# A change to a kernel

A Trainium2 kernel in raw Bass. Each change is traced through the code before it is run; then its result is given, and at the end why.

## The inputs

From the reference program:

~~~python
kernel_name = 'mk_decoder_postln_d2_seqx_r4_0ffa7b'
~~~

The reference program's inputs, by name, type and shape:

~~~text
x: float32 [4, 512, 512]
ctx_1024: float32 [4, 512, 256]
L0_attn_input_ln_w: float32 [512]
L0_attn_w_in: float32 [2048, 512]
L0_attn_conv_w: float32 [1024, 1, 4]
L0_attn_conv_b: float32 [1024]
L0_attn_w_x: float32 [160, 1024]
L0_attn_dt_ln_w: float32 [128]
L0_attn_b_ln_w: float32 [16]
L0_attn_c_ln_w: float32 [16]
L0_attn_w_dt: float32 [1024, 128]
L0_attn_b_dt: float32 [1024]
L0_attn_A_log: float32 [1024, 16]
L0_attn_D_skip: float32 [1024]
L0_attn_w_out: float32 [512, 1024]
L0_attn_pre_ff_ln_w: float32 [512]
L0_attn_w_gate: float32 [1408, 512]
L0_attn_w_up: float32 [1408, 512]
L0_attn_w_down: float32 [512, 1408]
L0_xattn_in_proj_w: float32 [512, 256]
L0_xattn_conv_w: float32 [512, 4]
L0_xattn_conv_b: float32 [512]
L0_xattn_x_proj_w: float32 [48, 512]
L0_xattn_dt_proj_w: float32 [512, 16]
L0_xattn_dt_proj_b: float32 [512]
L0_xattn_A_log: float32 [512, 16]
L0_xattn_D: float32 [512]
L0_ffn_gate_weight: float32 [8, 512]
L0_ffn_w_gate: float32 [8, 352, 512]
L0_ffn_w_up: float32 [8, 352, 512]
L0_ffn_w_down: float32 [8, 512, 352]
L0_ffn_sw_gate: float32 [704, 512]
L0_ffn_sw_up: float32 [704, 512]
L0_ffn_sw_down: float32 [512, 704]
L1_attn_w_norm: float32 [512]
L1_attn_w_qkv: float32 [512, 6144]
L1_attn_w_out: float32 [2048, 512]
L1_attn_pm: float32 [2, 32, 16, 64]
L1_xattn_Wq: float32 [128, 256]
L1_xattn_bq: float32 [128]
L1_xattn_Wk: float32 [128, 256]
L1_xattn_bk: float32 [128]
L1_ffn_router_weight: float32 [64, 512]
L1_ffn_router_bias: float32 [64]
L1_ffn_expert_bias: float32 [64, 512]
~~~

## The kernel

This version passes the check below. Parts that the changes do not touch are left out, as marked.

~~~python
import concourse.bass as bass
from concourse import mybir
from contextlib import ExitStack
P = 128
SEQS, TOK, HID = 4, 512, 512
KC = HID // P
TT = TOK // P
DI, NST, RANK, TAPS = 1024, 16, 128, 4
UC = DI // P
CTX, DIB, RANKB = 256, 512, 16
CC = CTX // P
ROWSB = 64
FF = 1408
FA = FF // P
EXP, FE, FS = 8, 352, 704
SHARED = -(-FS // P)
ROUTED = EXP * FE // P
FC = SHARED + ROUTED
TOPK = 2
NBLK = (TOPK * TOK + EXP * (P - 1)) // P
FB = [(i, min(P, FE - i)) for i in range(0, FE, P)]
HIDMAX = FA
HEADS, DH, SEG = 32, 64, 4
FOLDS = HEADS * DH // P
EXR = 64
NSLOT, SLOT = 5, 1024
NHB = 3
BC = 2 * NST
HOP, SLACK, LOAD = 0.15, 0.4, 4.5
EPS, EPS_LN = 1e-6, 1e-5
EPS_SEG = 1.1920929e-07
NEG = -3.0e38
_PACK = [("in_ln", KC), ("pre_ln", KC), ("conv_bA", UC), ("conv_wA", UC * TAPS), ("dt_bA", UC),
# ... lines 34 to 38 left out
COL = {}
PACK = 0
# ... lines 41 to 43 left out
UNITS = 3 * SEQS
PER = {"c_mm": 4, "c_up": 4, "c_conv": 4, "c_u": 4, "c_th": 4, "c_tr": 1, "c_tn": 1, "c_bc": 2,
# ... lines 46 to 49 left out
       "v": 4, "lv": 7, "vpart": 4, "down": 20, "gt": FA + SHARED, "gu": FA + SHARED, "th": FA + SHARED, "sg": FA + SHARED,
       "hid": FA + SHARED, "bx": NBLK, "xe_b": NBLK, "bg": 4 * NBLK, "bth": NBLK, "bsg": NBLK, "bhid": NBLK, "bt": NBLK, "te_b": NBLK,
       "bd": 2 * NBLK, "ye_b": NBLK, "msk": 1, "rank": 1, "pos": 1, "eid": 1, "scat": 16 * TOPK * TT, "gath0": 16 * TT, "gath1": 16 * TT,
       "cy": TT, "cz": TT, "nat": 5, "gz": TT, "g1": TT, "g2": TT, "route": 2, "rt": 21, "ft": 9, "rexp": 1,
       "qk": 2, "qk_sb": 2, "en": TT, "en_max": TT, "en_exp": TT, "en_t": TT, "att": TT,
       "en_rec": TT, "en_sc": TT, "score": 1, "sg_s": 5, "sg_p": 1, "seg_exp": 1, "att_t": 1, "att_sb": 1, "fexp": 1, "wm": 2,
       "wt_t": 1, "wt": 1, "xs": TT, "bn": 2, "y": TT, "res_t": 1}
def banks(b):
    return 4 if b else 2
def span(t, k):
    return (0, FA) if t == "ffn_down" else (0, SHARED)
def plan():
    nodes = {}
    def put(rank, task, engine, us, *after):
        nodes[task, engine] = (rank, us, [a if len(a) == 3 else a + (0,) for a in after if a])
    def chain(rank, task, parts, *after):
        for engine, us in parts:
            put(rank, task, engine, us, *after)
            after = ((task, engine),)
        return after[0]
# ... lines 70 to 101 left out
    for b in range(SEQS):
# ... lines 103 to 109 left out
        chain(60, ("c_bc", b, 0), [("pe", 3.6), ("dve", 2.1)], (("c_th", b, 3), "dve"),
              (("sb", NST * (3 * b - 2) - 1, 0), "dve") if b else None)
        put(20, ("hx_load", b, 0), "act", 0.1, (("p_mm", b - 1, 2 * UC - 1), "pe") if b else None)
        for k in range(KC):
            chain(20, ("p_sq", b, k), [("act", 0.6), ("pe", 0.9)], (("hx_load", b, 0), "act", 6),
                  (("p_sq", b, k - 2), "pe") if k >= 2 else None, (("c_bc", min(b, 1), 0), "dve"),
                  (("p_th", b - 1, UC - 1), "dve") if b else None, (("p_bs", b - 1, 0), "dve") if b else None)
        at = chain(20, ("p_nrm", b, 0), [("act", 2.7), ("dve", 2.9)], (("p_sq", b, KC - 1), "pe"))
        for n in range(UC):
            put(20, ("p_mm", b, n), "pe", 3.6, at, (("p_ev", b, n - banks(b)), "dve") if n >= banks(b) else None,
                (("p_mm", b, n - 1), "pe") if n else None, (("folded", 0, 0), "dve") if b == 1 else None,
                (("p_gz", b - 1, 2 * UC - 4 + n), "dve") if b > 1 and n < 4 else None)
            chain(20, ("p_ev", b, n), [("act", 0.75), ("dve", 2.6)], (("p_mm", b, n), "pe"),
                  (("p_ev", b, n - 1), "act") if n else None,
                  (("p_bb", b - 1, 1), "pe") if b > 1 else None, (("u_out", b - 1, n // 4), "act", 9) if b > 1 else None)
            chain(20, ("p_th", b, n), [("act", 0.6), ("dve", 0.7)], (("p_ev", b, n), "dve"))
            if b and n % 4 == 3:
                put(20, ("u_out", b, n // 4), "act", 0.1, (("p_th", b, n), "dve"))
        put(20, ("p_bc", b, 0), "pe", 3.6, (("p_th", b, UC - 1), "dve"))
        at = chain(20, ("p_bc", b, 1), [("pe", 3.6), ("act", 0.6)], (("p_bc", b, 0), "pe"))
        at = chain(20, ("p_bt", b, 0), [("pe", 0.9), ("act", 2.7), ("dve", 0.75)], at)
        put(20, ("p_bb", b, 0), "pe", 3.6, at)
# ... lines 132 to 135 left out
        for n in range(UC, 2 * UC):
            free = ("p_gz", b, n - banks(b)) if n >= UC + banks(b) else ("p_ev", b, n - banks(b)) if b else ("p_bs", b, 0)
            put(35, ("p_mm", b, n), "pe", 3.6, (free, "dve"), (("p_mm", b, n - 1), "pe"))
            chain(35, ("p_gz", b, n), [("act", 0.6), ("dve", 0.7)], (("p_mm", b, n), "pe"),
                  (("z_out", b - 1, (n - UC) // 4), "act", 9) if b > 1 else None,
                  (("p_gz", b, n - 1), "act") if n > UC else None)
# ... lines 142 to 149 left out
    for k in range(FOLDS):
        put(70, ("fold", 0, k), "pe", 2.8, (("p_gz", 0, 2 * UC - 1), "dve"), (("fold", 0, k - 1), "pe") if k else None)
    put(70, ("folded", 0, 0), "dve", 1.5, (("fold", 0, FOLDS - 1), "pe"))
    for b in range(SEQS):
        at = (("xmix", b - 1, TT - 1), "pe") if b else (("folded", 0, 0), "dve")
# ... lines 155 to 169 left out
        def hidden(kind, chunks, at, us):
            for c in chunks:
                wait = []
                if c - 2 >= chunks[0]:
                    wait.append(((kind + "_ev", b, c - 2), "dve"))
                if kind == "ffn" and b and c < 2:
                    wait.append((("bias_d", b - 1, 0), "dve"))
                put(30, (kind + "_mm", b, c), "pe", 3.6, at, *wait)
                put(30, (kind + "_mu", b, c), "pe", 3.6, ((kind + "_mm", b, c), "pe"))
                at = ((kind + "_mu", b, c), "pe")
                chain(30, (kind + "_ev", b, c), [("act", 0.6), ("dve", us)], ((kind + "_mm", b, c), "pe"),
                      (("c_bc", 1, 0), "dve") if kind == "ffn" and b == c == 0 else None,
                      (("bias_y", b - 1, 0), "dve", 4) if kind == "ffn" and b and c < 2 else None)
                nodes[(kind + "_ev", b, c), "dve"][2].append(at + (0,))
        def blocks(at):
            for j in range(NBLK):
                def first(n, lag=0):
                    put(30, ("bx", b, n), "pe", 1.5, (("bt", b, n - 2), "act") if n >= 2 else (("exp_ev", b, SHARED - 2 + n), "dve"),
                        (("scat", b, 0), "pool", 4.5) if n < 2 else None)
                    put(30, ("bx", b, n), "act", 0.65, (("bx", b, n), "pe"), (("bg", b, 4 * n - 5), "pe") if n >= 2 else None)
                def gates(n, ks):
                    for k in ks:
                        put(30, ("bg", b, 4 * n + k), "pe", 1.35, (("bg", b, 4 * n + k - 1), "pe") if k else (("bx", b, n), "act"),
                            (("bd", b, 2 * n - 3), "act") if n >= 2 and k == 0 else None)
                    if 3 in ks:
                        chain(30, ("bh", b, n), [("act", 0.55), ("dve", 1.1)], (("bg", b, 4 * n + 3), "pe"),
                              (("bt", b, n - 2), "pe") if n >= 2 else None)
                if j == 0:
                    first(0)
                    first(1)
                    gates(0, range(4))
                if j + 1 < NBLK:
                    gates(j + 1, (0, 1))
                put(30, ("bt", b, j), "pe", 1.2, (("bh", b, j), "dve"))
                put(30, ("bt", b, j), "act", 0.55, (("bt", b, j), "pe"), (("bd", b, 2 * j - 3), "pe") if j >= 2 else None)
                if j + 1 < NBLK:
                    gates(j + 1, (2, 3))
                if j + 2 < NBLK:
                    first(j + 2)
                put(30, ("bd", b, 2 * j), "pe", 1.85, (("bt", b, j), "act"))
                put(30, ("bd", b, 2 * j + 1), "pe", 0.95, (("bd", b, 2 * j), "pe"))
                put(30, ("bd", b, 2 * j + 1), "act", 0.75, (("bd", b, 2 * j + 1), "pe"))
            put(30, ("gath", b, 0), "pool", 8, (("bd", b, 2 * NBLK - 1), "act", 4))
            return ("bd", b, 2 * NBLK - 1), "act"
        def downs(kind, lo, hi, *after):
            for k in range(lo, hi):
                put(30, (kind + "_down", b, k), "pe", 3.6, ((kind + "_ev", b, hi - 1), "dve"),
                    ((kind + "_down", b, k - 1), "pe") if k > lo else None, *after)
            put(30, (kind + "_down", b, k), "dve", 2.9, ((kind + "_down", b, k), "pe"))
            return (kind + "_down", b, k), "dve"
        def norm(n, at, us):
            chain(30, ("ln", b, n), [("dve", us + 0.3), ("act", 5.6)], at)
            if n:
                chain(30, ("ln_t", b, n), [("pe", 3.6), ("act", 2.4)], (("ln", b, n), "act", -0.6))
            return ("ln_t" if n else "ln", b, n), "act"
# ... lines 225 to 265 left out
def lender(task):
    t, b, n = task
    if t in ("p_mm", "mix") and n % 2 == 0:
        return t, b, n + 1
    if t in ("p_bc", "p_bb") and n == 0:
        return t, b, 1
    if t == "att_qk" and n == 0:
# ... lines 273 to 277 left out
    if t in ("ffn_down", "exp_down") and (n - span(t, n)[0]) % 2 == 0:
        return t, b, min(n + 1, span(t, n)[1] - 1)
    return task if t in ("c_bc", "fold", "bg", "bd") else None
def schedule():
    nodes = plan()
    spot = {k: i for i, k in enumerate(nodes)}
    left = {k: len(v[2]) for k, v in nodes.items()}
    users = {}
    for k, (_, _, after) in nodes.items():
        for t, e, _ in after:
            users.setdefault((t, e), []).append(k)
    ready = {"pe": [], "act": [], "dve": [], "pool": []}
    for k in nodes:
        if not left[k]:
            ready[k[1]].append((0.0, k))
    free = dict.fromkeys(ready, 0.0)
    end, lent = {}, []
    order = {e: [] for e in ready}
    def start(x):
        at, (task, engine) = x
        if engine == "pe" and lender(task) and len(lent) >= NSLOT:
            at = max(at, end.get((lent[-NSLOT], "pe"), 1e9) + LOAD)
        return max(at, free[engine])
    while any(ready.values()):
        best = {e: min(start(x) for x in r) for e, r in ready.items() if r}
        engine = min(best, key=lambda e: best[e])
        limit = best[engine] + SLACK
        pick = min((x for x in ready[engine] if start(x) <= limit), key=lambda x: (nodes[x[1]][0], spot[x[1]]))
        begin, k = start(pick), pick[1]
        ready[engine].remove(pick)
        if engine == "pe" and lender(k[0]):
            lent.append(lender(k[0]))
        end[k] = free[engine] = begin + nodes[k][1]
        order[engine].append(k[0])
        for u in users.get(k, ()):
            left[u] -= 1
            if not left[u]:
                ready[u[1]].append((max(end[t, e] + lag + HOP for t, e, lag in nodes[u][2]), u))
    return order
SIGNALS = (
# ... lines 318 to 321 left out
    ["h_stat", "h_mm", "h_tr", "h_tstat", "h_bstat", "h_dtm", "b_row", "c_row",
     "h_sq", "h_ln", "h_rstd", "h_up", "h_th", "h_bsq", "dt_abs", "dt_exp", "dt_log", "da",
     "h_xn", "h_tap", "h_conv", "h_u", "h_gz", "h_tn", "h_bcf", "h_bc", "dt_one", "dt_sum", "dt_res", "delta",
     "dbu", "scan", "hc", "skip", "h_done", "firsts", "acc"] +
    ["mm", "gt", "gu", "fold", "folded", "down", "stat", "nat", "res_t", "route", "bx", "bg", "bt", "bd", "rank", "qk", "en", "en_t", "score",
     "att_t", "wt_t",
     "sq", "ln", "rstd", "th", "rexp", "qk_sb", "en_exp", "seg_exp", "att_sb", "fexp", "xs",
     "x1", "xn", "sg", "hid", "xe_b", "bth", "bsg", "bhid", "te_b", "ye_b", "msk", "pos", "eid", "scat", "gath0", "gath1", "cy", "cz",
     "count", "relay", "xb0", "xb1", "yst0", "yst1", "v", "lv", "vpart", "xe", "bst", "shift", "nrm", "gz", "g1", "g2", "rt", "en_max",
     "en_rec", "en_sc", "sg_s", "sg_p", "ft", "wm", "wt", "bn", "y", "resid", "att"])
def build(nc, pack, w_in, w_x, w_bc, w_dt, x_in_w, x_proj_w, x_dt_w, w_out, w_fgu, w_fdn, w_egu, w_edn,
          w_qk, ebias, w_qo, pm, xT, ctxT, out):
    f32, f32r, u32 = mybir.dt.float32, mybir.dt.float32r, mybir.dt.uint32
    ALU, ACT, AX = mybir.AluOpType, mybir.ActivationFunctionType, mybir.AxisListType
    with ExitStack() as ctx:
        def sb(name, shape, dt=f32):
            return ctx.enter_context(nc.sbuf_tensor(name, shape, dt))
        s = {n: ctx.enter_context(nc.semaphore(n)) for n in SIGNALS}
        every = range(min(x.num for x in s.values()), max(x.num for x in s.values()) + 1)
        ps = ctx.enter_context(nc.psum_tensor("ps", [P, 8, 512], f32))
        pk = sb("pk", [P, PACK])
# ... lines 343 to 363 left out
        X = sb("X", [P, KC, TOK])
        V = sb("V", [P, KC, TOK])
        T1 = sb("T1", [P, KC, TOK])
        T2 = sb("T2", [P, KC, TOK])
        R = sb("R", [P, TOK])
        hid = sb("hid", [P, HIDMAX, TOK])
        sm = sb("sm", [P, 76])
        egu = nc.dram_tensor("egu", [EXP, KC, P, 2 * FE], f32).ap()
        xrows = nc.dram_tensor("xrows", [NBLK * P, HID], f32).ap()
        yrows = nc.dram_tensor("yrows", [NBLK * P, HID], f32).ap()
        su = nc.dram_tensor("su", [SEQS, 2, P, 4 * TOK], f32).ap()
        sz = nc.dram_tensor("sz", [SEQS, 2, P, 4 * TOK], f32).ap()
        st = nc.dram_tensor("st", [SEQS, P, TOK], f32).ap()
        sr = nc.dram_tensor("sr", [SEQS, 2 * BC, TOK], f32).ap()
        edn = w_edn.rearrange("c p m -> (c p) m")
        def c(name, i=0, n=1, parts=P):
            return pk[0:parts, COL[name] + i:COL[name] + i + n]
        def dav(i):
            return da[:, i, :].rearrange("p (c t) -> p c t", t=TOK)
        def hbv(i):
            return hb[:, i, :].rearrange("p (c t) -> p c t", t=TOK)
# ... lines 385 to 395 left out
        S = hid[:, 8, :]
        aT = hid[:, 9, :]
        th = T1[:, 0:2, :]
        def ucb(b):
            return hid[:, 0:UC, :] if b else ucv
        def zb(b, g):
            return yg[:, g, :] if b == 0 else X[:, g, :] if g < 4 else T2[:, g - 4, :]
        def tnb(b):
            return T1[:, 0, :] if b else tn[:, :]
        def bcfb(b):
            return R[0:BC, :] if b else bcf[:, :]
        def bcrb(b):
            return T1[0:2 * BC, 1, :].bitcast(f32r) if b else bcr
        def bank(b, n):
            return n % 4 if b else 4 + 2 * (n % 2)
        def yb(b):
            return yb2[:, b % 2]
        def cx(b):
            return hid[:, 0:CC, :] if b < 2 else V[:, 0:CC, :]
        def htc(b):
            return hid[:, 2:4, :] if b < 2 else V[:, 2:4, :]
        at = {"sm": 0, "hid": 0}
        def small(n, home="sm"):
            at[home] += n
            return (sm if home == "sm" else hid[:, 10, :])[:, at[home] - n:at[home]]
        def small3(e, home="sm"):
            return small(TT * e, home).rearrange("p (t e) -> p t e", e=e)
        rm, rw = small3(EXP), small3(2, "hid")
        rs, r4, nmax, esum, shift = (small(TT) for _ in range(5))
        rq = rs
        re, rp, rf, rc = (small3(EXP, "hid") for _ in range(4))
        masks = small(TOPK * TT * EXP, "hid").rearrange("p (k t e) -> p k t e", t=TT, e=EXP)
        ri = small3(EXP, "hid").bitcast(u32)
        smx = small(P, "hid")
        picked = small(TOPK * TT * EXP, "hid")
        nblk, ends, starts, pos = (small(EXP, "hid") for _ in range(4))
        posu = small(EXP, "hid").bitcast(u32)
        eid, eidu, eoff = small(NBLK, "hid"), small(NBLK, "hid").bitcast(u32), small(NBLK, "hid").bitcast(u32)
        fl = hid[:, 6, 0:TT * EXR].rearrange("p (t e) -> p t e", e=EXR)
        fr = hid[:, 6, TT * EXR:2 * TT * EXR].rearrange("p (t e) -> p t e", e=EXR)
        fw = hid[:, 7, 0:TT * EXR].rearrange("p (t e) -> p t e", e=EXR)
        wT = hid[0:EXR, 10, :]
        bn = small3(6)
        mv = sb("mv", [P, TT, 2])
        Aneg = c("A_logA", 0, 12 * NST).rearrange("p (c n) -> p c n", n=NST)
        def wide(ap, n):
            return ap.unsqueeze(1).to_broadcast([ap.shape[0], n, ap.shape[-1]])
        BDk = R[:, 0:128].rearrange("p (c j) -> p c j", j=8)
        BDn = R[:, 128:256].rearrange("p (c j) -> p c j", j=8)
        BDv = T2[:, :, :].rearrange("p a t -> p (a t)").rearrange("p (c m) -> p c m", m=P)
        def of(name, b, v):
            return s[name], PER[name] * b + v
        order = schedule()
        def pieces(e):
            r, end, f, out = SHARED * P + e * FE, SHARED * P + (e + 1) * FE, 0, []
            while r < end:
                cc, m = divmod(r, P)
                w = min(P - m, end - r)
                out.append((cc, m, f, w))
                r, f = r + w, f + w
            return out
        def xb(j):
            return hid[:, 6 + j % 2, :]
        def xt(j):
            return hid[:, 8 + j % 2, :]
        def hb_(j):
            return T1[:, j % 2, 0:FE]
        def ht_(j):
            return X[:, 2 + j % 2, 0:3 * P]
        def yo(j):
            return X[:, j % 2, :]
        def loads():
            fold, n = 0, []
            downs = {}
            for t, b, i in order["pe"]:
                if t == "p_mm" and i % 2 == 0:
                    n.append((w_in[i // 2],) + of("h_mm", b, i + 2))
                elif t == "p_bc" and i == 0:
                    n.append((w_x,) + of("h_tr", b, 1))
                elif t == "p_bb" and i == 0:
                    n.append((w_bc,) + of("h_tr", b, 2))
                elif t == "dt_mm" and i == 0:
                    a = b % 3 - 1
                    n.append((w_dt[:, 512 * a:512 * a + 512] if a >= 0 else x_dt_w, s["h_dtm"], 4 * b + 4))
                    if b == 2:
                        n += [("relay", e, 0) for e in range(EXP)]
                elif t == "c_mm" and i == 0:
                    n.append((x_in_w,) + of("c_mm", b, 4))
                elif t == "c_bc":
                    n.append((x_proj_w,) + of("c_tr", b, 1))
                elif t == "fold":
                    n.append((w_qo[i], s["folded"], i + 1))
                elif t == "mix" and i % 2 == 0:
                    n.append((w_out[i // 2],) + of("mm", b, i // 2 + 1))
                elif t == "ffn_mm":
                    n.append((w_fgu[i],) + of("gu", b, i + 1))
                elif t == "exp_mm":
                    n.append((w_egu[i],) + of("gu", b, FA + i + 1))
                elif t == "bg":
                    j, k = divmod(i, 4)
                    if i == 0:
                        n += [("rows", b, 0), ("rows", b, 1)]
                    if k == 0:
                        n.append(("pick", b, j))
                    elif k == 3 and j + 2 < NBLK:
                        n.append(("rows", b, j + 2))
                    n.append(((k, j),) + of("bg", b, i + 1))
                elif t == "bd":
                    n.append(((4 + i % 2, i // 2),) + of("bd", b, i + 1))
                elif t in ("ffn_down", "exp_down") and (i - span(t, i)[0]) % 2 == 0:
                    lo, hi = span(t, i)
                    w = w_fdn if t == "ffn_down" else w_edn
                    m = min(2, hi - i)
                    src = w[i:i + m].rearrange("c p m -> p c m")
                    if i + m < hi:
                        fold += 1
                        n.append((src, s["fold"], fold))
                    else:
                        n.append((src,) + of("down", b, 4 if t == "ffn_down" else 8))
                elif t == "att_qk" and i == 0:
                    n.append((w_qk,) + of("qk", b, 2))
                elif t == "out":
                    n.append(b)
            return n
        with nc.Block(no_gpsimd_drain=True) as block:
            @block.sync
            def _(sp):
                sp.dma_start(pk[:, :], pack).then_inc(s["pk_in"], 16)
                used, picked_e, picked_r = [], {}, {}
                for item in loads():
                    if isinstance(item, int):
                        for t in range(TT):
                            sp.wait_ge(*of("y", item, t + 1))
                            sp.dma_start(out[item, t * P:(t + 1) * P, :], ynat[:, t, :]).then_inc(s["out_done"], 16)
                        continue
                    if item[0] == "relay":
                        e = item[1]
                        if e == 0:
                            sp.dma_start(eb[:, :], ebias).then_inc(s["eb_in"], 16)
                            sp.dma_start(xrows, edn[0:NBLK * P, :]).then_inc(s["relay"], 16)
                        for cc, m, f, w in pieces(e):
                            for g in range(2):
                                sp.dma_start(egu[e, :, :, g * FE + f:g * FE + f + w].rearrange("k p m -> p k m"),
                                             w_egu[cc].rearrange("p (g k m) -> p g k m", k=KC, m=P)[:, g, :, m:m + w])\
                                    .then_inc(s["relay"], 16)
                        continue
                    if item[0] == "rows":
                        _, b, j = item
                        if j < 2:
                            sp.wait_ge(*of("scat", b, 16 * TOPK * TT))
                        if j >= 2:
                            sp.wait_ge(*of("bx", b, j - 1))
                        elif b:
                            sp.wait_ge(*of("bx", b - 1, NBLK))
                        sp.dma_start(hid[:, 6 + j % 2, :], xrows[j * P:(j + 1) * P, :]).then_inc(s[f"xb{j % 2}"], 16)
                        continue
                    if item[0] == "pick":
                        _, b, j = item
                        if j == 0:
                            sp.wait_ge(*of("eid", b, 1))
                            if b == 0:
                                sp.wait_ge(s["relay"], 16 * (1 + 2 * sum(len(pieces(e)) for e in range(EXP))))
                        picked_e[j % 2] = sp.value_load(eidu[0:1, j:j + 1], min_val=0, max_val=EXP - 1)
                        picked_r[j % 2] = sp.value_load(eoff[0:1, j:j + 1], min_val=0, max_val=(EXP - 1) * FE)
                        continue
                    src, free, value = item
                    if isinstance(src, tuple):
                        part, j = src
                        if part < 4:
                            src = egu[bass.ds(picked_e[j % 2], 1), part, :, :].rearrange("o p m -> p (o m)")
                        else:
                            rows = edn[SHARED * P:, :] if part == 4 else edn[SHARED * P + 2 * P:, :]
                            src = rows[bass.ds(picked_r[j % 2], 2 * P if part == 4 else FE - 2 * P), :]
                            if part == 4:
                                src = src.rearrange("(a p) m -> p a m", p=P)
                    k = len(used)
                    if k >= NSLOT:
                        sp.wait_ge(*used[k - NSLOT])
                    used.append((free, value))
                    shape = src.shape
                    if len(shape) == 3:
                        dst = ring[:, k % NSLOT, 0:shape[1] * shape[2]].rearrange("p (a m) -> p a m", m=shape[2])
                    else:
                        dst = ring[0:shape[0], k % NSLOT, 0:shape[1]]
                    sp.dma_start(dst, src).then_inc(s[f"slot{k % NSLOT}"], 16)
                sp.wait_ge(s["out_done"], 16 * TT * SEQS)
            @block.tensor
            def _(pe):
                used = [0]
                def slot():
                    k = used[0]
                    used[0] += 1
                    pe.wait_ge(s[f"slot{k % NSLOT}"], 16 * (k // NSLOT + 1))
                    return ring[:, k % NSLOT, :]
                cur = {}
                def down(b, k, lo, hi, done):
                    if (k - lo) % 2 == 0:
                        cur["down"] = slot()
                    base = (k - lo) % 2 * HID
                    pe.wait_ge(*of("hid", b, done + hi - lo))
                    for e in range(TT):
                        i = pe.matmul(ps[:, e, :], hid[:, k - lo, e * P:(e + 1) * P], cur["down"][:, base:base + HID],
                                      start=(k == lo), stop=(k == hi - 1 and done > 0))
                        if k == hi - 1:
                            i.then_inc(s["down"], 1)
                    if (k - lo) % 2 == 1 and k < hi - 1:
                        i.then_inc(s["fold"], 1)
                def brow(n):
                    u, m = divmod(n, NST)
                    se, bc = (selr, bcr) if u % 3 else (selx, bcx)
                    pe.matmul(ps[:, 5, :], se[:, m:m + 1].to_broadcast([2 * BC, P]), bc, start=True, stop=True)\
                        .then_inc(s["b_row"], 1)
                for t, b, n in order["pe"]:
                    if t == "p_sq":
                        if n == 0:
                            pe.wait_ge(*of("c_bc", min(b, 1), 2))
                            if b:
                                pe.wait_ge(*of("h_rstd", b - 1, 3))
                        pe.wait_ge(*of("h_sq", b, n + 1))
                        pe.matmul(ps[:, 6, :], ones, ht[:, n % 2, :], start=(n == 0), stop=(n == KC - 1))\
                            .then_inc(s["h_stat"], 1)
                    elif t == "p_mm":
                        if n % 2 == 0:
                            cur["w"] = slot()
# ... lines 620 to 641 left out
                        i.then_inc(s["h_mm"], 1)
                    elif t == "p_bc":
                        if n == 0:
                            cur["x"] = slot()
# ... lines 646 to 717 left out
                    elif t == "sa":
# ... lines 719 to 724 left out
                        pe.matmul(ps[:, 7, :], se[:, NST + m:NST + m + 1].to_broadcast([2 * BC, P]), bc,
                                  start=True, stop=True).then_inc(s["c_row"], 1)
                    elif t == "fold":
                        w = slot()
                        if n == 0:
# ... lines 730 to 787 left out
                    elif t == "bx":
                        pe.wait_ge(s[f"xb{n % 2}"], 16 * (b * ((NBLK + 1 - n % 2) // 2) + n // 2 + 1))
                        if n < 2:
                            pe.wait_ge(*of("hid", b, FA + SHARED - 1 + n))
# ... lines 792 to 796 left out
                    elif t == "bg":
                        j, k = divmod(n, 4)
                        w = slot()
                        if k == 0:
                            pe.wait_ge(*of("xe_b", b, j + 1))
                        pe.matmul(ps[:, 2 * (j % 2), 0:FE], xt(j)[:, k * P:(k + 1) * P], w[:, 0:FE],
                                  start=(k == 0), stop=(k == KC - 1))
                        if k == 0 and j >= 2:
                            pe.wait_ge(*of("ye_b", b, j - 1))
                        pe.matmul(ps[:, 2 * (j % 2) + 1, 0:FE], xt(j)[:, k * P:(k + 1) * P], w[:, FE:2 * FE],
                                  start=(k == 0), stop=(k == KC - 1)).then_inc(s["bg"], 1)
                    elif t == "bt":
# ... lines 809 to 812 left out
                    elif t == "bd":
# ... lines 814 to 817 left out
                        for i, (f, rows) in enumerate(FB):
                            if i // 2 == half:
                                o = i % 2 * HID
                                x = pe.matmul(ps[:, 2 * (j % 2) + 1, :], ht_(j)[0:rows, f:f + P], w[0:rows, o:o + HID],
                                              start=(i == 0), stop=(i == len(FB) - 1))
                        x.then_inc(s["bd"], 1)
                    elif t == "ffn_down":
                        down(b, n, 0, FA, 0)
                    elif t == "exp_down":
                        if n == 0:
                            pe.wait_ge(*of("ye_b", b, NBLK))
                        down(b, n, 0, SHARED, FA)
                    elif t == "res_t":
# ... lines 831 to 934 left out
            def _(act):
                cnt = {"ln": 0, "h_ln": 0}
                def rstd(dst, src, key, eps, parts=P, scale=1.0):
                    pre = "h_" if key == "h" else ""
                    n = cnt[pre + "ln"] = cnt[pre + "ln"] + 1
                    act.preload_act_table_set("natural_log_exp_and_others")
                    act.activation(dst, src, ACT.Ln, bias=c("eps", eps, 1, parts), scale=scale).then_inc(s[pre + "ln"], 1)
                    act.wait_ge(s[pre + "ln"], n)
                    act.activation(dst, dst, ACT.Exp, scale=-0.5).then_inc(s[pre + "rstd"], 1)
                def exps(n):
                    u, m = divmod(n, NST)
                    for k in range(4):
                        i = act.activation(dav(n % 2)[:, k, 1:], dl[:, k, 1:], ACT.Exp,
                                           scale=Aneg[:, (4 * (u % 3 - 1) if u % 3 else UC) + k, m:m + 1])
                    i.then_inc(s["da"], 1)
# ... lines 950 to 962 left out
                for t, b, n in order["act"]:
# ... lines 964 to 1055 left out
                    elif t == "t_load1":
# ... lines 1057 to 1060 left out
                        act.dma_start(bcr.bitcast(f32), sr[b]).then_inc(s["t_in"], 16)
                    elif t == "p_bc" and n:
                        act.wait_ge(*of("h_tr", b, 1))
                        if b > 1:
# ... lines 1065 to 1159 left out
                    elif t == "bh":
                        act.wait_ge(*of("bg", b, 4 * n + 4))
                        if n >= 2:
                            act.wait_ge(*of("bt", b, n - 1))
                        act.activation(hb_(n), ps[:, 2 * (n % 2), 0:FE], ACT.Tanh, scale=0.5).then_inc(s["bth"], 1)
                    elif t == "bt":
                        act.wait_ge(*of("bt", b, n + 1))
# ... lines 1167 to 1169 left out
                    elif t == "bd":
                        j = n // 2
                        act.wait_ge(*of("bd", b, n + 1))
                        done = b * ((NBLK + 1 - j % 2) // 2) + j // 2
                        if done:
                            act.wait_ge(s[f"yst{j % 2}"], 16 * done)
# ... lines 1176 to 1242 left out
            def _(dve):
                def spread(b, n, src):
                    for e in range(TT):
                        i = dve.bn_stats(bn[:, e, :], src[:, e, :])
                    i.then_inc(s["bst"], 1)
                    dve.wait_ge(*of("bst", b, 3 * n + 1))
                    for e in range(TT):
                        i = dve.bn_aggr(mv[:, e, :], bn[:, e, :])
                    i.then_inc(s["bst"], 1)
                    dve.wait_ge(*of("bst", b, 3 * n + 2))
                    dve.tensor_scalar(mv[:, :, 0], mv[:, :, 0], -1.0, None, ALU.mult).then_inc(s["bst"], 1)
                def grow(b, base):
                    for e in range(TT):
                        dve.wait_ge(*of("down", b, base + e + 1))
                        dve.tensor_tensor(nat[:, e, :], ps[:, e, :], nat[:, e, :], ALU.add).then_inc(s["vpart"], 1)
# ... lines 1258 to 1261 left out
                def stage(name, i):
                    steps[name] += 1
                    i.then_inc(s[name], 1)
                    dve.wait_ge(s[name], steps[name])
                def step(i):
                    stage("rt", i)
                def fstep(i):
                    stage("ft", i)
                def conv(pre, b, n, home, dst, w):
                    dve.wait_ge(*of(pre + "_up", b, n + 1))
                    for tap in (2, 1, 0):
                        lag = 3 - tap
                        i = dve.scalar_tensor_tensor(out=dst[:, lag:], in0=ps[:, home, 0:TOK - lag],
                                                     scalar=c(w, n * TAPS + tap), in1=dst[:, lag:],
                                                     op0=ALU.mult, op1=ALU.add)
                        if tap:
                            stage("h_tap", i)
                        else:
                            i.then_inc(s[pre + "_conv"], 1)
                def silu(pre, b, n, h, u):
                    dve.wait_ge(*of(pre + "_th", b, n + 1))
                    dve.scalar_tensor_tensor(out=u, in0=h, scalar=1.0, in1=u, op0=ALU.add, op1=ALU.mult)\
                        .then_inc(s[pre + "_u"], 1)
                def dbu(n):
                    m = n % NST
                    dve.wait_ge(s["b_row"], n + 1)
                    if m >= NHB:
                        dve.wait_ge(s["acc"], n - NHB + 1)
                    dve.tensor_tensor(hbv(m % NHB), du[:, :, :], wide(ps[:, 5, :], 4), ALU.mult).then_inc(s["dbu"], 1)
# ... lines 1291 to 1310 left out
                for t, b, n in order["dve"]:
# ... lines 1312 to 1420 left out
                    elif t == "bh":
                        g = 2 * (n % 2)
                        dve.wait_ge(*of("bth", b, n + 1))
                        dve.scalar_tensor_tensor(out=hb_(n), in0=hb_(n), scalar=1.0, in1=ps[:, g, 0:FE],
                                                 op0=ALU.add, op1=ALU.mult).then_inc(s["bsg"], 1)
                        dve.wait_ge(*of("bsg", b, n + 1))
                        dve.scalar_tensor_tensor(out=hb_(n), in0=hb_(n), scalar=0.5, in1=ps[:, g + 1, 0:FE],
                                                 op0=ALU.mult, op1=ALU.mult).then_inc(s["bhid"], 1)
                    elif t == "comb":
# ... lines 1430 to 1497 left out
                    elif t == "route_c":
                        pr = ps[:, 4, 0:(TT + 1) * EXP].rearrange("p (t e) -> p t e", e=EXP)
                        many = picked.rearrange("p (e m) -> p e m", m=EXP)
                        both = picked.rearrange("p (k t e) -> p k t e", t=TT, e=EXP)
                        past = smx[:, 0:NBLK * EXP].rearrange("p (j e) -> p j e", e=EXP)
                        if b:
                            dve.wait_ge(*of("gath1", b - 1, 16 * TT))
                            dve.wait_ge(*of("bg", b - 1, 4 * NBLK))
                        dve.wait_ge(*of("rank", b, 1))
                        step(dve.tensor_tensor(many, pr[:, TT, :].unsqueeze(2).to_broadcast([P, EXP, EXP]),
# ... lines 1508 to 1517 left out
                        dve.tensor_copy(posu, pos).then_inc(s["pos"], 1)
                        step(dve.tensor_tensor(past, wide(ends, NBLK),
                                               count[:, 0:NBLK].unsqueeze(2).to_broadcast([P, NBLK, EXP]), ALU.is_le))
                        step(dve.tensor_reduce(eid, past, AX.X, ALU.add))
                        dve.tensor_scalar(eidu, eid, float(EXP - 1), None, ALU.min)
                        dve.tensor_scalar(eoff, eid, float(EXP - 1), float(FE), ALU.min, ALU.mult).then_inc(s["eid"], 1)
                    elif t == "att_row":
                        dve.wait_ge(*of("en", b, n + 1))
# ... lines 1526 to 1556 left out
                    elif t == "xmix":
                        dve.wait_ge(*of("down", b, 12 + n + 1))
                        dve.tensor_tensor(nat[:, n, :], ps[:, n, :], nat[:, n, :], ALU.add).then_inc(s["lv"], 1)
                    elif t == "bias_a":
                        pf = ps[:, 0, 0:TT * EXR].rearrange("p (t e) -> p t e", e=EXR)
                        dve.wait_ge(*of("route", b, 2))
                        fstep(dve.tensor_tensor(fl[:, :, :], pf, wide(c("rbias", 0, EXR), TT), ALU.add))
                        for e in range(TT):
                            i = dve.max(rm[:, e, :], fl[:, e, :])
                        fstep(i)
                        fstep(dve.tensor_tensor(fl[:, :, :], fl[:, :, :], rm[:, :, 0:1].to_broadcast([P, TT, EXR]), ALU.subtract))
                    elif t == "bias_b":
                        dve.wait_ge(*of("fexp", b, 1))
                        fstep(dve.tensor_reduce(rs, fl[:, :, :], AX.X, ALU.add))
                        fstep(dve.reciprocal(rs, rs))
                        fstep(dve.tensor_tensor(fl[:, :, :], fl[:, :, :], rs.unsqueeze(2).to_broadcast([P, TT, EXR]), ALU.mult))
                        for e in range(TT):
                            i = dve.max(rm[:, e, :], fl[:, e, :])
                        fstep(i)
                        for e in range(TT):
                            i = dve.match_replace(fr[:, e, :], rm[:, e, :], fl[:, e, :], 0.0)
                        fstep(i)
                        dve.tensor_tensor(fw[:, :, :], fl[:, :, :], fr[:, :, :], ALU.subtract).then_inc(s["wm"], 1)
                        fstep(dve.tensor_reduce(rs, rm[:, :, :], AX.X, ALU.add))
                        dve.tensor_scalar(rs, rs, 1.0, None, ALU.add).then_inc(s["wm"], 1)
                    elif t == "bias_c":
                        dve.wait_ge(*of("wt_t", b, 1))
                        dve.tensor_copy(wT, ps[0:EXR, 0, :]).then_inc(s["wt"], 1)
                    elif t == "bias_d":
                        for e in range(TT):
                            dve.wait_ge(*of("down", b, 16 + e + 1))
                            i = dve.tensor_tensor(T1[:, e, :], ps[:, e, :], T1[:, e, :], ALU.add)
                        i.then_inc(s["lv"], 1)
                        dve.wait_ge(*of("lv", b, 7))
                        for e in range(TT):
                            i = dve.bn_stats(bn[:, e, :], T1[:, e, :])
                        i.then_inc(s["bn"], 1)
                        dve.wait_ge(*of("bn", b, 1))
                        for e in range(TT):
                            i = dve.bn_aggr(mv[:, e, :], bn[:, e, :])
                        i.then_inc(s["bn"], 1)
                    elif t == "bias_y":
                        dve.wait_ge(*of("rstd", b, 8))
                        for e in range(TT):
                            dve.tensor_scalar(ynat[:, e, :], T1[:, e, :], mv[:, e, 0:1], r4[:, e:e + 1],
                                              ALU.subtract, ALU.mult).then_inc(s["y"], 1)
            @block.gpsimd
            def _(pool):
                pool.memset(BDk[:, :, :], 0.0).then_inc(s["memz"], 1)
                pool.memset(BDn[:, :, :], 0.0).then_inc(s["memz"], 1)
                pool.memset(BDv[:, :, :], 0.0).then_inc(s["memz"], 1)
                for t, b, n in order["pool"]:
                    if t == "t_sq":
                        pool.wait_ge(*of("x1", b, KC))
                        pool.wait_ge(*of("x_in", b, 16))
                        pool.tensor_tensor(X[:, :, :], X[:, :, :], V[:, :, :], ALU.add).then_inc(s["resid"], 1)
                    elif t == "scat":
                        pool.wait_ge(*of("pos", b, 1))
                        pool.wait_ge(*of("nrm", b, TT))
                        if b == 0:
                            pool.wait_ge(s["relay"], 16 * (1 + 2 * sum(len(pieces(e)) for e in range(EXP))))
                        else:
                            pool.wait_ge(*of("bx", b - 1, NBLK))
                        for k in range(TOPK):
                            for e in range(TT):
                                o = k * TT + e
                                pool.indirect_dma_start(xrows, bass.IndirectOffsetOnAxis(ap=posu[:, o:o + 1], axis=0),
                                                        nat[:, e, :], None).then_inc(s["scat"], 16)
                    elif t == "gath":
                        pool.wait_ge(*of("ye_b", b, NBLK))
                        pool.wait_ge(s["yst0"], 16 * (b + 1) * ((NBLK + 1) // 2))
                        pool.wait_ge(s["yst1"], 16 * (b + 1) * (NBLK // 2))
                        for k, name in enumerate(("gath0", "gath1")):
                            for e in range(TT):
                                o = k * TT + e
                                pool.indirect_dma_start(hid[:, 6 + e, :] if k else X[:, e, :], None, yrows,
                                                        bass.IndirectOffsetOnAxis(ap=posu[:, o:o + 1], axis=0))\
                                    .then_inc(s[name], 16)
                    elif t == "dt_b":
                        pool.wait_ge(s["dt_exp"], b + 1)
                        pool.tensor_tensor(dl[:, :, :], dl[:, :, :], hbv(1), ALU.add).then_inc(s["dt_sum"], 1)
                    elif t == "dt_c":
                        pool.wait_ge(s["dt_res"], 2 * b + 1)
                        pool.memset(da[:, :, :].rearrange("p i (c t) -> p (i c) t", t=TOK)[:, :, 0:1], 0.0)\
                            .then_inc(s["firsts"], 1)
                    elif t == "sb":
                        u, m = divmod(b, NST)
                        pool.wait_ge(s["hc"], b + 1)
                        if m < NST - 1:
                            pool.wait_ge(s["scan"], b + 2)
                        if m:
                            pool.wait_ge(s["acc"], b)
                        else:
                            pool.wait_ge(s["skip"], u + 1)
                        sums = yb(u // 3) if m == NST - 1 and u % 3 == 0 else ya[:, :, :]
                        pool.tensor_tensor(sums, ya[:, :, :], hbv(m % NHB), ALU.add).then_inc(s["acc"], 1)
        nc.all_engine_barrier(sems_to_clear=every)
def kernel(**inputs):
    import numpy as np
    import concourse.bacc as _bacc
    from concourse import mybir as _mybir
    from concourse.bass_utils import run_bass_kernel_spmd as _run
    g = {k: np.asarray(v) for k, v in inputs.items()}
    f = np.float32
    def cols(v, n):
        v = v.reshape((n, P) + v.shape[1:])
        return np.moveaxis(v, 0, 1).reshape(P, -1)
    def tiles(w, mc, kc):
        return np.ascontiguousarray(w.reshape(mc, P, kc, P).transpose(0, 3, 2, 1)).reshape(mc, P, kc * P)
    pack = np.zeros((P, PACK), f)
    def put(name, v):
        v = v.reshape(v.shape[0], -1)
        pack[:v.shape[0], COL[name]:COL[name] + v.shape[1]] = v
    A, B, M, D, E, F = "L0_attn_", "L0_xattn_", "L0_ffn_", "L1_attn_", "L1_xattn_", "L1_ffn_"
    put("in_ln", cols(g[A + "input_ln_w"], KC))
    put("pre_ln", cols(g[A + "pre_ff_ln_w"], KC))
    put("conv_bA", cols(g[A + "conv_b"], UC))
    put("conv_wA", cols(g[A + "conv_w"].reshape(DI, TAPS), UC))
    put("dt_bA", cols(g[A + "b_dt"], UC))
    put("DA", cols(g[A + "D_skip"], UC))
    put("A_logA", cols(g[A + "A_log"], UC))
# ... lines 1678 to 1691 left out
    rows = np.arange(64)
    put("group", ((rows[:, None] % 32 == np.arange(ROUTED * 4)[None] // (FE // 32)) & (rows[:, None] % 32 < EXP)).astype(f))
    put("ident", np.eye(P, dtype=f))
    put("gate", cols(np.ascontiguousarray(g[M + "gate_weight"].T), KC))
# ... lines 1696 to 1708 left out
    arrays = {
# ... lines 1710 to 1719 left out
        "w_fdn": g[A + "w_down"].T.reshape(FA, P, HID),
        "w_egu": np.concatenate([tiles(up_all[0], FC, KC), tiles(up_all[1], FC, KC)], axis=2),
        "w_edn": dn_all.reshape(FC, P, HID),
        "w_qk": np.concatenate([tiles(g[E + "Wq"], 1, CC)[0], tiles(g[E + "Wk"], 1, CC)[0]], axis=1),
# ... lines 1724 to 1732 left out
    for name, a in arrays.items():
        a = np.ascontiguousarray(a)
        feeds["in_" + name] = a
        args.append(nc.dram_tensor("in_" + name, a.shape, _mybir.dt.from_np(a.dtype), kind="ExternalInput").ap())
    args.append(nc.dram_tensor("out", (SEQS, TOK, HID), _mybir.dt.float32, kind="ExternalOutput").ap())
# ... lines 1738 to 1741 left out
~~~

## The check

Each version is built for the chip and then run in the instruction-level simulator with its race detector on. The run must end, and the outputs must be finite and agree with the reference within bounds. A version can fail by a data race, a semaphore race, a deadlock, NaN or inf, wrong values, a read of memory that it has not written, or a refusal by the build. The simulator fills memory that was never written with NaN and refuses most reads of bytes that still belong to an earlier tile.

## Change 1, to the kernel above

~~~diff
--- before.py
+++ after.py
@@ -454,6 +454,12 @@
                 out.append((cc, m, f, w))
                 r, f = r + w, f + w
             return out
+        copies = [(xrows, edn[0:NBLK * P, :])]
+        for e in range(EXP):
+            for cc, m, f, w in pieces(e):
+                for g in range(2):
+                    copies.append((egu[e, :, :, g * FE + f:g * FE + f + w].rearrange("k p m -> p k m"),
+                                   w_egu[cc].rearrange("p (g k m) -> p g k m", k=KC, m=P)[:, g, :, m:m + w]))
         def xb(j):
             return hid[:, 6 + j % 2, :]
         def xt(j):
@@ -465,20 +471,21 @@
         def yo(j):
             return X[:, j % 2, :]
         def loads():
-            fold, n = 0, []
+            fold, left, n = 0, 0, []
             downs = {}
             for t, b, i in order["pe"]:
                 if t == "p_mm" and i % 2 == 0:
                     n.append((w_in[i // 2],) + of("h_mm", b, i + 2))
-                elif t == "p_bc" and i == 0:
+                if t == "p_mm" and b and i % 2 == 0:
+                    n += [("relay", k, 0) for k in range(left, min(left + 3, len(copies)))]
+                    left = min(left + 3, len(copies))
+                if t == "p_bc" and i == 0:
                     n.append((w_x,) + of("h_tr", b, 1))
                 elif t == "p_bb" and i == 0:
                     n.append((w_bc,) + of("h_tr", b, 2))
                 elif t == "dt_mm" and i == 0:
                     a = b % 3 - 1
                     n.append((w_dt[:, 512 * a:512 * a + 512] if a >= 0 else x_dt_w, s["h_dtm"], 4 * b + 4))
-                    if b == 2:
-                        n += [("relay", e, 0) for e in range(EXP)]
                 elif t == "c_mm" and i == 0:
                     n.append((x_in_w,) + of("c_mm", b, 4))
                 elif t == "c_bc":
@@ -529,15 +536,9 @@
                             sp.dma_start(out[item, t * P:(t + 1) * P, :], ynat[:, t, :]).then_inc(s["out_done"], 16)
                         continue
                     if item[0] == "relay":
-                        e = item[1]
-                        if e == 0:
+                        if item[1] == 0:
                             sp.dma_start(eb[:, :], ebias).then_inc(s["eb_in"], 16)
-                            sp.dma_start(xrows, edn[0:NBLK * P, :]).then_inc(s["relay"], 16)
-                        for cc, m, f, w in pieces(e):
-                            for g in range(2):
-                                sp.dma_start(egu[e, :, :, g * FE + f:g * FE + f + w].rearrange("k p m -> p k m"),
-                                             w_egu[cc].rearrange("p (g k m) -> p g k m", k=KC, m=P)[:, g, :, m:m + w])\
-                                    .then_inc(s["relay"], 16)
+                        sp.dma_start(*copies[item[1]]).then_inc(s["relay"], 16)
                         continue
                     if item[0] == "rows":
                         _, b, j = item
@@ -554,7 +555,7 @@
                         if j == 0:
                             sp.wait_ge(*of("eid", b, 1))
                             if b == 0:
-                                sp.wait_ge(s["relay"], 16 * (1 + 2 * sum(len(pieces(e)) for e in range(EXP))))
+                                sp.wait_ge(s["relay"], 16 * len(copies))
                         picked_e[j % 2] = sp.value_load(eidu[0:1, j:j + 1], min_val=0, max_val=EXP - 1)
                         picked_r[j % 2] = sp.value_load(eoff[0:1, j:j + 1], min_val=0, max_val=(EXP - 1) * FE)
                         continue
@@ -1614,7 +1615,7 @@
                         pool.wait_ge(*of("pos", b, 1))
                         pool.wait_ge(*of("nrm", b, TT))
                         if b == 0:
-                            pool.wait_ge(s["relay"], 16 * (1 + 2 * sum(len(pieces(e)) for e in range(EXP))))
+                            pool.wait_ge(s["relay"], 16 * len(copies))
                         else:
                             pool.wait_ge(*of("bx", b - 1, NBLK))
                         for k in range(TOPK):
~~~

### Trace

1. The hunks in order.
   - Hunk 1 adds the host list `copies`: one `xrows` fill, then two `egu` copies per piece.
   - Hunk 2 changes `loads()`: a counter `left` is added, up to three ("relay", k, 0) items follow each even `p_mm` with b >= 1, an `elif` becomes two `if`s, and the relay block at `dt_mm` b == 2 is removed.
   - Hunk 3 changes the SP relay branch: one copy per item, with `eb` loaded at item 0.
   - Hunk 4 changes the SP wait at the first pick to `16 * len(copies)`.
   - Hunk 5 makes the same change to the pool wait in `scat` for b == 0.
   - Touched: DRAM `xrows` and `egu`, SBUF `eb`, semaphores `relay` and `eb_in`. No PSUM bank and no new allocation.

2. Count of copies. SHARED = ceil(704/128) = 6, so expert e starts at row 768 + 352e. For e = 0, m = 0 and the widths are 128, 128, 96: 3 pieces. For e = 1, m = 96 and they are 32, 128, 128, 64: 4 pieces. For e = 2, m = 64 and they are 64, 128, 128, 32: 4 pieces. For e = 3, m = 32 and they are 96, 128, 128: 3 pieces. The offset returns to 0 at e = 4, so the total is 2 * 14 = 28. `len(copies)` = 1 + 56 = 57. The old target was 16 * (1 + 56) = 912 and the new one is 16 * 57 = 912.

3. Are all 57 emitted? `p_mm` runs n = 0..15 for each b, so there are 8 even values for each of b = 1, 2, 3, or 24 places. At three per place that allows 72. b = 1 emits items 0..23 and b = 2 emits 24..47. For b = 3, n = 0 emits 48..50, n = 2 emits 51..53 and n = 4 emits 54..56. `left` is then 57, and later places give an empty range. Item 0 comes once, so `eb_in` receives 16 once, as before. `relay` reaches 912 exactly.

4. Branch structure. For `p_mm` the first `if` appends the weight, the second appends relays, and the third chain starts with `t == "p_bc"`, which no `p_mm` matches. For other tasks the chain is the same as before. With b = 0 and even n only the weight is appended. The weight ring count `k = len(used)` ignores relays, because the relay branch does `continue` before `used.append`. Slots and free values are unchanged.

5. Operands. Each `egu` destination is `egu[e, :, :, g*FE+f : +w]` rearranged to p k m, and the source is the same view of `w_egu[cc]`. These are the removed expressions, now built once in Python. `edn`, `xrows`, `egu` and `pieces` are all defined before `copies`. The closure does not capture late variables, since the access patterns are built within the loops. Destination columns per (e, g) are disjoint: for e = 1, f runs 0, 32, 160, 288 with widths 32, 128, 128, 64, ending at 352. No two copies overlap, so their completion order does not matter.

6. Is a read of `egu` or `xrows` still ordered after the copies? SP reads `egu` only for tuple items with part < 4, issued after the first pick, whose wait is `relay` >= 912. Pool writes `xrows` in `scat` b = 0 after the same wait. 912 is the full total, so no partial sum can satisfy it; the Trainium skill's DMA page says only the full increment means that all data has landed. SP reads `xrows` in "rows" after `scat` completes. The data ordering closes.

7. Can SP block before it has issued all copies? SP is one in-order stream. The pick of b = 0 sits at `bg` (0, 0), and "rows" just before it waits on `scat` b = 0, which itself waits for `relay` 912. If `p_mm` (3, 4) came after `bg` (0, 0) in `order["pe"]`, SP would wait for a scatter that waits for copies behind it. The question is therefore the place of `p_mm` (3, 4) in PE order.

8. Edges of the projections. `p_mm` b = 1 needs `folded`; `p_sq` for b >= 1 needs `c_bc` (1, 0), which needs `sb` 15, the end of unit 0. `p_mm` (b, 0..3) for b > 1 needs `p_gz` (b-1, 12..15). `hx_load` b needs the last `p_mm` of b-1. None of these printed edges needs the feed-forward or the experts of sequence 0. So sequences 1 to 3 may project while units 1 and 2 of sequence 0 scan, and `su`, `sz`, `st`, `sr` hold a store per sequence.

9. Is that order forced? `p_mm` for b >= 1 writes banks n % 4, that is 0..3, and `ucb(b)` is `hid[:, 0:UC, :]`, while `zb` is X and T2. `ffn` and the expert blocks of sequence 0 write `hid`, X, T1 and banks 0..3. `ffn_ev` (0, 0) names only `c_bc` (1, 0), so the buffers of projections 2 and 3 need an order from elsewhere in the chain. Since the untouched code passes with those shared buffers, late projections mixed into the experts would overwrite them: `hid[:, 6]` and `hid[:, 7]` are both `xb` and part of `ucb`. The edges that decide are in left-out lines 132 to 169.

10. Time estimate for the same order. PE work per projected sequence is about 16 * 3.6 plus some 20, roughly 80 µs, or 240 for three. 32 scan steps of several µs each, followed by the mix and attention work, are of that size. The first half has rank 20, ahead of rank 30 for experts; the second half has rank 35. `bg` (0, 0) further needs the whole ffn and routing of sequence 0. `p_mm` (3, 4) lies in the rank 20 half. The shared buffers and these ranks point to `p_mm` (3, 4) being earlier; the place itself is not printed.

11. Ring waits between relays. Before `p_mm` (3, 4) SP waits only for slot frees raised by PE tasks earlier in the order, and relays have no wait. No relay holds PE except by queue time. Pool also runs `sb` before `scat` by its own order, which is unchanged.

12. `eb` moves from the load of `dt_mm` b == 2 to that of `p_mm` (1, 0). Its allocation is in a hidden block, and its reader presumably waits on `eb_in`. The printed lines give no overlay for `eb`, and the increment is unchanged, so no fault follows from them.

13. Weighing. The count, the views, the data order and the ring all close. The riskiest point is the in-order SP wait of `relay` >= 912 at the first pick, with the last copy behind `p_mm` (3, 4); it closes if the projections precede the experts of sequence 0, as the shared `hid`, X and bank use requires. The remaining doubts are a hang through a different schedule and an early `eb` load. The forecast is a pass.

Verdict before the run: it passes the check (chance of passing: 82 in 100).

### Result

The version passed the check. It also gave the right result on a Trainium2 chip.

## Why change 1 passed

A near version deadlocked:

~~~text
DeadlockException: Deadlock detected!
simulate(): machine quiescent with 16 timeline(s) still parked — deadlock:
  Core 0: PL is stuck at I-17733 (RegisterMove, just before kernel.py:1624): relay (Sem222) is 768 and must be >= 912. Everything found on this core that adds to it has run; SP I-222 (DMACopy, kernel.py:541) is the last in program order.
  Core 0: DVE is stuck at I-14656 (TensorTensor
~~~

From that version to this one:

~~~diff
--- before.py
+++ after.py
@@ -478,6 +478,6 @@
                     n.append((w_in[i // 2],) + of("h_mm", b, i + 2))
                 if t == "p_mm" and b and i % 2 == 0:
-                    n += [("relay", k, 0) for k in range(left, min(left + 2, len(copies)))]
-                    left = min(left + 2, len(copies))
+                    n += [("relay", k, 0) for k in range(left, min(left + 3, len(copies)))]
+                    left = min(left + 3, len(copies))
                 if t == "p_bc" and i == 0:
                     n.append((w_x,) + of("h_tr", b, 1))
~~~

The easiest place to break is the count of copies handed out. The removed block issued every copy at one point; the new one rations them: `n += [("relay", k, 0) for k in range(left, min(left + 3, len(copies)))]`. `pieces` gives 3, 4, 4, 3 pieces for each four experts, 28 in all, so `copies` holds 1 + 2 * 28 = 57 entries. Even `p_mm` tasks with `b` of 1, 2 or 3 give 3 * 8 = 24 places. Three at each allow 72, so all 57 are issued, and 57 * 16 = 912 meets `pool.wait_ge(s["relay"], 16 * len(copies))`.

The near version differs only in `left + 2`. It issues 24 * 2 = 48 copies, and 48 * 16 = 768. Its message says exactly that: `relay` "is 768 and must be >= 912", and everything found that adds to it has run. The nine missing copies are never in the stream.

The rule comes from the code and the message: the rationed increments must sum to the awaited total. They must also be issued before SP stops at `sp.wait_ge(*of("scat", b, 16 * TOPK * TT))`, since the scatter itself waits for `relay`. The last three copies follow `p_mm` (3, 4). Its place in the order rests on left-out lines; the pass shows that it comes early enough.

The trace in hindsight. Steps 2 and 3 decided it: 57 copies, room for 72, total 912. All those numbers recount correctly.

Step 9, "`ffn_ev` (0, 0) names only `c_bc` (1, 0)": the printed edges also name `ffn_mm` (0, 0) on PE and `ffn_mu` (0, 0).

Step 13, "wait of `relay` >= 912 at the first pick": late copies would first stop SP at the `scat` wait of "rows", which precedes the pick, as step 7 had said.

Step 10, "The shared buffers and these ranks point to `p_mm` (3, 4) being earlier": the ranks alone do not show this, since `hx_load` (3, 0) needs `p_mm` (2, 15), which has rank 35, behind the experts' rank 30.

Steps 9 to 11 rested in part on left-out edges and a time estimate, and step 12 on a hidden block for `eb`. The pass settles that the last copies precede the scatter's wait and that the earlier `eb` load is harmless in this build; the chip run also gave the right result.

To carry over. When a block of copies is rationed over places in a schedule, multiply places by ration and compare with the list length and the awaited semaphore total, then check that the last copy is issued before its queue can block on work that waits for that total.
